# A change to a kernel

A Trainium2 kernel in raw Bass. Each change is traced through the code before it is run; then its result is given, and at the end why.

## The inputs

From the reference program:

~~~python
kernel_name = 'mk_hybrid_d1_jaxref_r4_4eb8dd'
~~~

The reference program's inputs, by name, type and shape:

~~~text
L0_attn_a_x: float32 [4, 1024, 256]
L0_attn_a_Wq: float32 [256, 256]
L0_attn_a_Wk: float32 [256, 256]
L0_attn_a_Wv: float32 [256, 256]
L0_attn_a_Wo: float32 [256, 256]
L0_attn_b_w_qkv: float32 [768, 256]
L0_attn_b_w_fc: float32 [256, 256]
L0_attn_b_b_fc: float32 [256]
L0_attn_b_gamma: float32 [256]
L0_attn_b_beta: float32 [256]
L0_ffn_norm_scale: float32 [256]
L0_ffn_gate_w: float32 [256, 8]
L0_ffn_gate_b: float32 [8]
L0_ffn_mlp1_w: float32 [8, 256, 1024]
L0_ffn_mlp1_b: float32 [8, 1024]
L0_ffn_mlp2_w: float32 [8, 512, 256]
L0_ffn_mlp2_b: float32 [8, 256]
~~~

## The kernel

This version passes the check below. Parts that the changes do not touch are left out, as marked.

~~~python
from contextlib import ExitStack
import concourse.bass as bass
from concourse import mybir
F32 = mybir.dt.float32
BF16 = mybir.dt.bfloat16
I32 = mybir.dt.int32
ALU = mybir.AluOpType
ACT = mybir.ActivationFunctionType
AX = mybir.AxisListType
P = 128
B, S, D = 4, 1024, 256
T = B * S
NT = T // P
KD = D // P
EPS = 1e-5
H, DK = 16, 16
HG = 4
U = B * H // HG
# ... lines 19 to 26 stand in the diff
KI = I // P
LIMIT, ALPHA = 7.0, 1.702
MT = 2 * T // P + E
SLOTS = MT * P
def paired(eng, count, body, lead=1):
    pairs = count // 2
    for i in range(lead):
        for s in range(2):
            body(2 * i + s, s, i == 0, i == pairs - 1)
    if pairs > lead + 1:
        with eng.Fori(lead, pairs - 1, 1) as i:
            for s in range(2):
# ... lines 39 to 44 stand in the diff
    def sb(self, name, shape, dt=F32):
        return self.ctx.enter_context(self.nc.sbuf_tensor(self.tag + name, shape, dt))
    def ps(self, name, shape, dt=F32):
        return self.ctx.enter_context(self.nc.psum_tensor(self.tag + name, shape, dt))
    def sem(self, name):
        s = self.ctx.enter_context(self.nc.semaphore(self.tag + name))
        if self.spent is not None:
            assert s.num not in [t.num for t in self.spent], "a spent semaphore is used again"
            self.spent.append(s)
        return s
    def pool_dma_sem(self, name):
        return self.whole.enter_context(self.nc.semaphore(self.tag + name))
def project_qkv(nc, mem, g, x_dram, qk_dram, v_dram):
    CH = T // 512
# ... lines 59 to 64 left out
    part = mem.sb("part", [P, 2, 3, 512], BF16)
    rest = mem.sb("rest", [P, 2, 512])
    vpad = mem.sb("vpad", [P, 2, 4, H, PAD])
# ... lines 68 to 71 left out
    w_in = mem.sem("w_in")
    x_in = [mem.sem(f"x_in{s}") for s in range(2)]
    stats_done, mv_done, std_done, rstd_done = (mem.sem(s) for s in ("stats_d", "mv_d", "std_d", "rstd_d"))
    n_done, t_done, nT0_done, nT1_done = (mem.sem(s) for s in ("n_d", "t_d", "nT0_d", "nT1_d"))
    qk_done, hi_done, rest_done, mid_done, lo_done = (mem.sem(s) for s in ("qk_d", "hi_d", "rest_d", "mid_d", "lo_d"))
    v0_done, v1_done, v0_copied, v1_copied = (mem.sem(s) for s in ("v0_d", "v1_d", "v0_c", "v1_c"))
    pad_done = mem.sem("pad_d")
    part_out = [mem.pool_dma_sem(f"part_out{s}") for s in range(2)]
    v_out = [mem.pool_dma_sem(f"v_out{s}") for s in range(2)]
    with nc.Block() as block:
        @block.sync
        def _(sp):
            for m, w in enumerate((g["WqT"], g["WkT"], g["WvT"])):
                sp.dma_start(w3[:, m], w.rearrange("(k p) n -> p k n", p=P)).then_inc(w_in, 16)
            def step(c, s, first, last):
                if not first:
                    sp.wait_ge(x_in[s], 8 * (c - s))
                sp.dma_start(g["X"][:, bass.ds(c * 4, 4), :],
                             x_dram[bass.ds(c * 512, 512), :].rearrange("(t p) d -> p t d", p=P)
                             ).then_inc(x_in[s], 16)
            paired(sp, CH, step)
        @block.gpsimd
        def _(pool):
            pool.memset(vpad[:, :, :, :, DK:PAD], 0.0).then_inc(pad_done, 1)
            pool.wait_ge(pad_done, 1)
            pool.memset(vpad[:, :, :, :, DK:DK + 1], 1.0).then_inc(pad_done, 1)
            def step(c, s, first, last):
                for m in range(4):
                    slot = m % 2
                    pool.wait_ge(mid_done, 4 * c + m + 1)
                    pool.tensor_tensor(part[:, slot, 2], rest[:, slot], part[:, slot, 1],
# ... lines 103 to 110 stand in the diff
                    pool.dma_start(v_dram[bass.ds(2 * (c - s) + hg, 1), s * 512:(s + 1) * 512, :]
                                   .rearrange("u (t p) d -> p (u t) d", p=P),
                                   vpad[:, s, :, hg * 4:hg * 4 + 4, :].rearrange("p t h d -> p t (h d)")
                                   ).then_inc(v_out[s], 16)
            paired(pool, CH, step)
            for s in range(2):
                pool.wait_ge(part_out[s], 48 * 2 * CH)
                pool.wait_ge(v_out[s], 64 * CH // 2)
        @block.scalar
        def _(act):
# ... lines 121 to 124 left out
            def step(c, s, first, last):
                act.wait_ge(t_done, c + 1)
                act.copy(nT[:, s, 1, :], p_t[:, 1, :]).then_inc(nT1_done, 1)
                for m in range(4):
                    slot = m % 2
                    act.wait_ge(qk_done, 4 * c + m + 1)
                    if not (first and s == 0 and m < 2):
                        act.wait_ge(part_out[slot], 96 * c + 48 * (m // 2))
                    act.copy(part[:, slot, 0], p_qk[:, slot, :]).then_inc(hi_done, 1)
                    act.wait_ge(rest_done, 4 * c + m + 1)
                    act.copy(part[:, slot, 1], rest[:, slot]).then_inc(mid_done, 1)
# ... lines 136 to 145 left out
        def _(dve):
            def statistics(c, s):
                for t in range(4):
                    last = dve.bn_stats(stats[:, t, :], tile_of(g["X"], c * 4 + t))
# ... lines 150 to 160 left out
                    last = dve.tensor_scalar(n[:, s, t, :], tile_of(g["X"], c * 4 + t), mv[:, s, t, 0:1],
                                             rstd[:, s, t:t + 1], ALU.subtract, ALU.mult)
# ... lines 163 to 169 left out
            def step(c, s, first, last):
                more = not (last and s == 1)
# ... lines 172 to 177 left out
                for m in range(4):
                    slot = m % 2
# ... lines 180 to 201 left out
        def _(pe):
            pe.wait_ge(w_in, 48)
            def step(c, s, first, last):
# ... lines 205 to 208 left out
                for k in range(KD):
                    for t in range(4):
                        mm = pe.transpose(p_t[:, k, t * P:(t + 1) * P], n[:, s, t, k * P:(k + 1) * P], g["ident"][:, :])
                mm.then_inc(t_done, 1)
                pe.wait_ge(nT0_done, c + 1)
                pe.wait_ge(nT1_done, c + 1)
                for m in range(4):
                    if not (first and s == 0 and m < 2):
                        pe.wait_ge(rest_done, 4 * c + m - 1)
                    for k in range(KD):
                        mm = pe.matmul(p_qk[:, m % 2, :], w3[:, m // 2, k, (m % 2) * P:(m % 2 + 1) * P],
                                       nT[:, s, k, :], start=(k == 0), stop=(k == KD - 1))
                    mm.then_inc(qk_done, 1)
                for half, (copied, done) in enumerate(((v0_copied, v0_done), (v1_copied, v1_done))):
                    if not (first and s == 0):
                        pe.wait_ge(copied, c)
                    for t in range(2):
                        for k in range(KD):
                            mm = pe.matmul(p_v[:, half, t, :], nT[:, s, k, (2 * half + t) * P:(2 * half + t + 1) * P],
# ... lines 228 to 233 stand in the diff
        hs = (2 * pair, 2 * pair + 1)
        for qb in range(2):
            w = (qb + 1) * P
            items.append(([(h, qb, 0, w, j * w) for j, h in enumerate(hs)], hs, w, qb))
        for qb in range(2, QB):
            for h in hs:
                w = min((qb + 1) * P, 512)
                items.append(([(h, qb, 0, w, 0)], (h,), w, qb))
        for qb in range(4, QB):
            w = (qb - 3) * P
            if w <= 2 * P:
                items.append(([(h, qb, 512, w, j * w) for j, h in enumerate(hs)], hs, w, qb + 4))
# ... lines 246 to 287 stand in the diff
            def max_rows(u, s):
# ... lines 289 to 308 stand in the diff
            def step(u, s, first, last):
                for kb in range(QB):
                    pool.wait_ge(exp_done, NS * u + ends[kb])
                    diag = Pt[:, kb % 2, :, kb * P:(kb + 1) * P]
                    pool.nop(nofuse=True)
                    pool.affine_select(out=diag, in_=diag, compare_op=ALU.is_ge, fill=0.0, base=0,
                                       pattern=[[0, HG], [1, P]], channel_multiplier=-1).then_inc(mask_done, 1)
            paired(pool, U, step)
        @block.scalar
        def _(act):
            def copy_out(u, c):
                act.wait_ge(pv_done, QB * u + (4 if c == 0 else QB))
                if not (isinstance(u, int) and u == 0):
                    act.wait_ge(o_out[c], 16 * u)
                act.copy(OT[:, c, :], p_o[:, c, :]).then_inc(o_copied[c], 1)
            def store(u, c):
                act.wait_ge(o_copied[c], u + 1)
                act.dma_start(o_dram[bass.ds(u, 1), :, c * 512:(c + 1) * 512].rearrange("u p t -> (u p) t"),
                              OT[:, c, :]).then_inc(o_out[c], 16)
            def step(u, s, first, last):
                for i, (kb, h) in enumerate(steps):
                    act.wait_ge(st_done, NS * u + i + 1)
                    if not (first and s == 0 and kb < 2):
                        act.wait_ge(pv_done, QB * u + kb - 1)
                    ring = p_st[:, i % 2]
                    if kb < 4:
                        out = Pt[:, kb % 2, h, kb * P:S]
                        inp = ring.rearrange("p a b -> p (a b)")[:, kb * P:S]
                    else:
                        out = Pt[:, kb % 2, h:h + 2, kb * P:S]
                        inp = ring[:, :, kb * P - 512:512]
                    act.activation(out, inp, ACT.Exp, scale=DK ** -0.5).then_inc(exp_done, 1)
# ... lines 341 to 344 left out
                    if i == ends[4]:
                        copy_out(u, 0)
                    if i == ends[4] + 1:
                        store(u, 0)
            paired(act, U, step)
            copy_out(U - 1, 1)
            store(U - 1, 1)
            for c in range(2):
# ... lines 353 to 365 stand in the diff
                dve.wait_ge(mx_step, 4 * u + 2)
                dve.scalar_tensor_tensor(out=mrest[:, :, :], in0=mx[:, :, 0:8], scalar=-1.0, in1=mpart[:, 0],
                                         op0=ALU.mult, op1=ALU.subtract).then_inc(mx_step, 1)
                dve.wait_ge(mx_step, 4 * u + 3)
# ... lines 370 to 394 stand in the diff
                    diagonal = k0 + kw == (qb + 1) * P
                    mm = pe.matmul(out, Qst[0:ROWS, s, h, qb * P:(qb + 1) * P], Kst[0:ROWS, s, h, k0:k0 + kw],
                                   start=True, stop=True, skip_group_check=True)
                    if diagonal:
# ... lines 399 to 411 stand in the diff
                else:
                    spans = [(h + j, j, kb * P - 512, 512) for j in range(2)]
                for hh, bank, a, b in spans:
                    q0 = a + (512 * bank if kb < 4 else 512)
# ... lines 416 to 461 stand in the diff
    W = HG * P
    Ot = mem.sb("Ot", [P, 2, HG, P])
    rec = mem.sb("rec", [P, 2, H])
    On = mem.sb("On", [P, 2, D])
    OnT = mem.sb("OnT", [P, 2, D])
    wo = mem.sb("wo", [P, KD, D])
    p_r = mem.ps("p_r", [P, 2, W])
    p_t = mem.ps("p_t", [P, 2, 512])
    p_x = mem.ps("p_x", [P, 2, 512])
    w_in = mem.sem("w_in")
    o_in = [mem.sem(f"o_in{s}") for s in range(2)]
    rows_done, rec_done, on_done, onT_done, t_done, px_done, x_done, st_done = (
        mem.sem(s) for s in ("rows_d", "rec_d", "on_d", "onT_d", "t_d", "px_d", "x_d", "st_d"))
    with nc.Block() as block:
        @block.sync
        def _(sp):
            sp.dma_start(wo[:, :, :], g["WoT"].rearrange("(k p) n -> p k n", p=P)).then_inc(w_in, 16)
            def step(j, s, first, last):
                if not first:
                    sp.wait_ge(rows_done, j - 1)
                src = o_dram[bass.ds((j // QB) * HG, HG), :, bass.ds((j % QB) * P, P)]
                sp.dma_start(Ot[:, s], src.rearrange("u p t -> p u t")).then_inc(o_in[s], 16)
            paired(sp, NT, step)
        @block.tensor
        def _(pe):
            pe.wait_ge(w_in, 16)
            def finish(j, s, first):
                pe.wait_ge(on_done, j + 1)
                for k in range(KD):
                    mm = pe.transpose(p_t[:, s, k * P:(k + 1) * P], On[:, s, k * P:(k + 1) * P], g["ident"][:, :])
                mm.then_inc(t_done, 1)
                pe.wait_ge(onT_done, j + 1)
                for k in range(KD):
                    mm = pe.matmul(p_x[:, s, 0:D], OnT[:, s, k * P:(k + 1) * P], wo[:, k, :],
                                   start=(k == 0), stop=(k == KD - 1))
                mm.then_inc(px_done, 1)
            def step(j, s, first, last):
                pe.wait_ge(o_in[s], 8 * (j - s) + 16)
                if not first:
                    pe.wait_ge(on_done, j - 1)
                for u in range(HG):
                    mm = pe.transpose(p_r[:, s, u * P:(u + 1) * P], Ot[:, s, u, :], g["ident"][:, :])
                mm.then_inc(rows_done, 1)
                if not (first and s == 0):
                    finish(j - 1, 1 - s, first)
# ... lines 507 to 510 left out
            def step(j, s, first, last):
                act.wait_ge(t_done, j + 1)
                act.copy(OnT[:, s, :], p_t[:, s, 0:D]).then_inc(onT_done, 1)
            paired(act, NT, step)
        @block.vector
        def _(dve):
            def add(j, s):
                dve.wait_ge(px_done, j + 1)
                x = tile_of(g["X"], j)
                dve.tensor_tensor(x, p_x[:, s, 0:D], x, ALU.add).then_inc(x_done, 1)
            def step(j, s, first, last):
                if not first:
                    dve.wait_ge(x_done, j - 1)
                dve.wait_ge(rows_done, j + 1)
                rows = p_r[:, s, :].rearrange("p (h c) -> p h c", c=PAD)
                dve.reciprocal(rec[:, s, :], rows[:, :, DK]).then_inc(rec_done, 1)
                if not first:
                    dve.bn_stats(tile_of(g["st6"], j - 2), tile_of(g["X"], j - 2))
                dve.wait_ge(rec_done, j + 1)
                dve.tensor_tensor(On[:, s, :].rearrange("p (h d) -> p h d", d=DK), rows[:, :, 0:DK],
                                  rec[:, s, :].unsqueeze(2).to_broadcast([P, H, DK]), ALU.mult).then_inc(on_done, 1)
                if not (first and s == 0):
                    add(j - 1, 1 - s)
# ... lines 534 to 542 left out
def route(nc, mem, g, xs_dram):
# ... lines 544 to 553 left out
    work = mem.sb("work", [P, NT, E])
# ... lines 555 to 566 left out
    c_in, chain, roots, n_done, t_done, added, tp_done, tT_done, l_done = (
        mem.sem(s) for s in ("c_in", "chain", "roots", "n_d", "t_d", "added", "tp_d", "tT_d", "l_d"))
    diff_done, exp_done, picks_done, counts_done, slots_done = (
        mem.sem(s) for s in ("diff_d", "exp_d", "picks_d", "cnt_d", "slots_d"))
    scattered = mem.pool_dma_sem("scattered")
    with nc.Block() as block:
# ... lines 573 to 582 left out
            def step(j, s, first, last):
                act.wait_ge(tp_done, j + 1)
                act.copy(tT[:, s, :], p_t[:, s, 0:D]).then_inc(tT_done, 1)
# ... lines 586 to 589 left out
        def _(dve):
            count = [0]
            def link(ins):
                count[0] += 1
                ins.then_inc(chain, 1)
                dve.wait_ge(chain, count[0])
# ... lines 596 to 603 left out
            def step(j, s, first, last):
                if not first:
                    dve.wait_ge(added, j - 1)
                    dve.wait_ge(tp_done, j - 1)
                dve.tensor_scalar(n[:, s, :], tile_of(g["X"], j), g["mv"][:, bass.ds(j, 1), 0],
                                  inv[:, 0, bass.ds(j, 1)], ALU.subtract, ALU.mult).then_inc(n_done, 1)
                dve.wait_ge(n_done, j + 1)
                dve.scalar_tensor_tensor(out=t[:, s, :], in0=n[:, s, :], scalar=inv[:, 1, bass.ds(j, 1)],
                                         in1=srep[:, :], op0=ALU.mult, op1=ALU.mult).then_inc(t_done, 1)
# ... lines 613 to 651 left out
            for r in range(2):
                link(dve.tensor_tensor(work[:, :, :], oh[r][:, :, :], cum[:, :, :].rearrange("p e i -> p i e"), ALU.mult))
                link(dve.tensor_reduce(fslot[:, 0:NT], work[:, :, :], AX.X, ALU.add))
                dve.tensor_copy(g["slot"][:, r, :], fslot[:, 0:NT]).then_inc(slots_done, 1)
# ... lines 656 to 660 left out
        def _(pe):
            pe.wait_ge(c_in, 48)
            def logits(j, s):
                pe.wait_ge(tT_done, j + 1)
                for k in range(KD):
                    mm = pe.matmul(p_l[:, bass.ds(E * j, E)], tT[:, s, k * P:(k + 1) * P], gw[:, k, :],
                                   start=(k == 0), stop=(k == KD - 1), skip_group_check=True)
                mm.then_inc(l_done, 1)
            def step(j, s, first, last):
                pe.wait_ge(t_done, j + 1)
                if not first:
                    pe.wait_ge(tT_done, j - 1)
                for k in range(KD):
                    mm = pe.transpose(p_t[:, s, k * P:(k + 1) * P],
                                      t[:, s, k * P:(k + 1) * P], g["ident"][:, :])
                mm.then_inc(tp_done, 1)
                if not (first and s == 0):
                    logits(j - 1, 1 - s)
# ... lines 679 to 686 left out
            def step(j, s, first, last):
                pool.wait_ge(t_done, j + 1)
                x = tile_of(g["X"], j)
                pool.tensor_tensor(x, x, n[:, s, :], ALU.add)
                pool.tensor_copy(tile_of(g["R"], j), t[:, s, :]).then_inc(added, 1)
# ... lines 692 to 700 left out
def experts(nc, mem, g, xs_dram, ys_dram):
# ... lines 702 to 714 left out
    xs_in = [mem.sem(f"xs_in{s}") for s in range(2)]
    y_out = [mem.sem(f"y_out{s}") for s in range(2)]
    tp_done, tT_done, g_done, l_done, glu_done, sig_done, lin_done, prod_done, hid_done, hp_done, hT_done, py_done, y_done = (
        mem.sem(s) for s in ("tp_d", "tT_d", "g_d", "l_d", "glu_d", "sig_d", "lin_d", "prod_d", "hid_d", "hp_d",
                             "hT_d", "py_d", "y_d"))
    with nc.Block() as block:
        @block.sync
        def _(sp):
            def store(j, s):
                sp.wait_ge(y_done, j + 1)
                sp.dma_start(ys_dram[bass.ds(j * P, P), :], y[:, s, :]).then_inc(y_out[s], 16)
            def step(j, s, first, last):
                if not (isinstance(j, int) and j < 2):
                    sp.wait_ge(tp_done, j - 1)
                sp.dma_start(xs[:, s, :], xs_dram[bass.ds(j * P, P), :]).then_inc(xs_in[s], 16)
                if not (isinstance(j, int) and j < 4):
                    store(j - 4, s)
# ... lines 732 to 737 left out
        def _(pe):
            pe.wait_ge(g["w_in"], 2 * 16 * E)
            def rows(j, s, first):
# ... lines 741 to 743 left out
                for k in range(KD):
                    mm = pe.transpose(p_t[:, k * P:(k + 1) * P], xs[:, s, k * P:(k + 1) * P], g["ident"][:, :])
                mm.then_inc(tp_done, 1)
            def up(j, s, e, half, bank, done, read, first):
# ... lines 748 to 753 left out
                pe.matmul(bank[:, s, :], g["pick_e"][:, bass.ds(e, 1), :].rearrange("p a n -> p (a n)"),
                          g["b1"][:, cols], start=False, stop=True).then_inc(done, 1)
            def hidden_rows(j, s, first):
# ... lines 757 to 759 left out
                for k in range(KI):
                    mm = pe.transpose(p_h[:, k * P:(k + 1) * P], hid[:, s, k * P:(k + 1) * P], g["ident"][:, :])
                mm.then_inc(hp_done, 1)
# ... lines 763 to 773 left out
            def step(j, s, first, last):
                e = pe.value_load(g["expert"][0:1, bass.ds(j, 1)], min_val=0, max_val=E - 1)
                pe.wait_ge(tT_done, j + 1)
                if not (last and s == 1):
                    rows(j + 1, 1 - s, False)
                up(j, s, e, 0, p_g, g_done, glu_done, first)
                if not (first and s == 0):
                    hidden_rows(j - 1, 1 - s, first)
                up(j, s, e, 1, p_l, l_done, lin_done, first)
                if not (first and s == 0):
                    down(j - 1, 1 - s, first)
# ... lines 785 to 803 left out
            def step(j, s, first, last):
                if not (last and s == 1):
                    rows(j + 1, 1 - s, first and s == 0)
                act.wait_ge(glu_done, j + 1)
                if not first:
                    act.wait_ge(hid_done, j - 1)
                act.activation(sig[:, s, :], glu[:, s, :], ACT.Sigmoid, scale=ALPHA).then_inc(sig_done, 1)
                if not (first and s == 0):
                    hidden(j - 1, 1 - s, first)
                    result(j - 1, 1 - s, first)
# ... lines 814 to 818 left out
            def step(j, s, first, last):
                dve.wait_ge(g_done, j + 1)
                dve.tensor_scalar(glu[:, s, :], p_g[:, s, :], LIMIT, None, ALU.min).then_inc(glu_done, 1)
                dve.wait_ge(l_done, j + 1)
                dve.tensor_scalar(lin[:, s, :], p_l[:, s, :], LIMIT, -LIMIT, ALU.min, ALU.max).then_inc(lin_done, 1)
                dve.wait_ge(lin_done, j + 1)
                dve.scalar_tensor_tensor(out=lin[:, s, :], in0=lin[:, s, :], scalar=1.0, in1=glu[:, s, :],
                                         op0=ALU.add, op1=ALU.mult).then_inc(prod_done, 1)
                dve.wait_ge(prod_done, j + 1)
                dve.wait_ge(sig_done, j + 1)
                if not first:
                    dve.wait_ge(hp_done, j - 1)
                dve.tensor_tensor(hid[:, s, :], lin[:, s, :], sig[:, s, :], ALU.mult).then_inc(hid_done, 1)
            paired(dve, MT, step)
def combine(nc, mem, g, ys_dram, out=None):
# ... lines 834 to 837 left out
    half_done, x_done, st_done, stored = (mem.sem(s) for s in ("half_d", "x_d", "st_d", "stored"))
# ... lines 839 to 871 left out
def attend_b(nc, mem, g, spent):
    SCALE = D ** -0.5
    before = list(spent)
# ... lines 875 to 893 left out
    c_in, ww_done, ww_read, std_done, inv_done, n_done, nb_done, all_done = (
        mem.sem(s) for s in ("c_in", "ww_d", "ww_r", "std_d", "inv_d", "n_d", "nb_d", "all_d"))
    w_done = mem.sem("w_d")
    w_read = [mem.sem(f"w_r{s}") for s in range(2)]
    ns_done, rep_done, pv_done, vs_done = (mem.sem(s) for s in ("ns_d", "rep_d", "pv_d", "vs_d"))
    s_done, m_done, nm_done, e_done, r_done, t_done, h_done, st_done = (
        mem.sem(s) for s in ("s_d", "m_d", "nm_d", "e_d", "r_d", "t_d", "h_d", "st_d"))
# ... lines 901 to 906 left out
    with nc.Block() as block:
# ... lines 908 to 917 left out
        def _(pool):
            pool.wait_ge(c_in, 80)
            def body(b, first):
                pool.wait_ge(n_done, b + 1)
                pool.wait_ge(w_done, IT * b + 4)
                for t in range(QB):
                    last = pool.tensor_tensor(n[:, t, :], n[:, t, :], bias[:, :], ALU.add)
                last.then_inc(nb_done, 1)
            batches(pool, body)
        @block.scalar
        def _(act):
            act.activation(std[:, :], g["mv"][:, :, 1], ACT.Sqrt, bias=g["eps"][:, :]).then_inc(std_done, 1)
            def body(b, first):
                for i in range(0, IT, 2):
                    act.wait_ge(w_done, IT * b + i + 1)
                    act.copy(target(i), p_w[:, 0, :]).then_inc(w_read[0], 1)
                for q in range(QB):
                    s = q % 2
                    if not (first and q < 2):
                        act.wait_ge(t_done, QB * b + q - 1)
                    act.wait_ge(nm_done, QB * b + q + 1)
                    scores = p_s[:, s].rearrange("p a b -> p (a b)")
                    act.activation(scores, scores, ACT.Exp, scale=SCALE, bias=small[:, s, 1:2],
                                   accum_out=small[:, s, 2:3]).then_inc(e_done, 1)
            batches(act, body)
        @block.vector
        def _(dve):
# ... lines 945 to 951 left out
            def body(b, first):
# ... lines 953 to 956 left out
                    last = dve.tensor_scalar(n[:, t, :], tile_of(g["X"], j), g["mv"][:, bass.ds(j, 1), 0],
                                             inv[:, bass.ds(j, 1)], ALU.subtract, ALU.mult)
# ... lines 959 to 986 left out
                dve.wait_ge(pv_done, b + 1)
# ... lines 988 to 1011 left out
        def _(pe):
            pe.wait_ge(c_in, 80)
            for i in range(2):
                if i:
                    pe.wait_ge(ww_read, 2)
                for k in range(KD):
                    for e in range(KD):
                        lhs = wn[e][:, 2 * i, k * P:(k + 1) * P]
                        rhs = wn[e][:, 1, :] if i == 0 else wfT[:, e, 0:D]
                        mm = pe.matmul(p_w[:, k, 0:D], lhs, rhs, start=(e == 0), stop=(e == KD - 1))
                    mm.then_inc(ww_done, 1)
            pe.wait_ge(ww_read, 4)
            def body(b, first):
# ... lines 1025 to 1028 left out
                for i in range(4):
                    free(i)
                    k, half = i // 2, i % 2
                    for t in range(4):
                        mm = pe.transpose(p_w[:, i % 2, t * P:(t + 1) * P], n[:, 4 * half + t, k * P:(k + 1) * P],
                                          g["ident"][:, :])
                    mm.then_inc(w_done, 1)
                for i in range(4, IT):
                    free(i)
                    ko, half = (i - 4) // 2, i % 2
                    for k in range(KD):
                        mm = pe.matmul(p_w[:, i % 2, :], Mw[:, k, ko * P:(ko + 1) * P], nT[:, k, half * 512:(half + 1) * 512],
                                       start=(k == 0), stop=(k == KD - 1))
                    mm.then_inc(w_done, 1)
                for s in range(2):
                    pe.wait_ge(w_read[s], IT // 2 * (b + 1))
                for q in range(QB):
                    if not (first and q < 2):
                        pe.wait_ge(e_done, QB * b + q - 1)
                    for half in range(2):
                        for k in range(KD):
                            mm = pe.matmul(p_s[:, q % 2, half, :], gT[:, k, q * P:(q + 1) * P],
                                           nT[:, k, half * 512:(half + 1) * 512], start=(k == 0), stop=(k == KD - 1))
                    mm.then_inc(s_done, 1)
                    if q == 0:
# ... lines 1054 to 1056 left out
                        for k in range(KD):
                            mm = pe.matmul(p_v[:, 0:D], nsum_rep[:, k, :], Nw[:, k, :], start=(k == 0), stop=(k == KD - 1))
                        mm.then_inc(pv_done, 1)
            batches(pe, body)
def add_b(nc, mem, g):
# ... lines 1062 to 1066 left out
    c_in, std_done, inv_done, a_done, scaled, shifted, x_done, st_done = (
        mem.sem(s) for s in ("c_in", "std_d", "inv_d", "a_d", "scaled", "shifted", "x_d", "st_d"))
# ... lines 1069 to 1079 left out
            def step(j, s, first, last):
                x = tile_of(g["X"], j)
                pool.tensor_tensor(x, x, bet[:, :], ALU.add).then_inc(shifted, 1)
                pool.wait_ge(a_done, j + 1)
                pool.tensor_tensor(a[:, s, :], a[:, s, :], gam[:, :], ALU.mult).then_inc(scaled, 1)
# ... lines 1085 to 1091 left out
                x = tile_of(g["X"], j)
# ... lines 1093 to 1095 left out
            def step(j, s, first, last):
                if not first:
                    dve.wait_ge(x_done, j - 1)
                dve.tensor_scalar(a[:, s, :], tile_of(g["R"], j), g["mv2"][:, bass.ds(j, 1), 0], inv[:, bass.ds(j, 1)],
                                  ALU.subtract, ALU.mult).then_inc(a_done, 1)
                if not first:
                    dve.bn_stats(tile_of(g["st6"], j - 2), tile_of(g["X"], j - 2))
                if not (first and s == 0):
                    finish(j - 1, 1 - s)
# ... lines 1105 to 1113 left out
def constants(nc, mem, g, xs_dram):
    g["ident"] = mem.sb("ident", [P, P])
    g["identb"] = mem.sb("identb", [P, P], BF16)
    g["maskb"] = mem.sb("maskb", [P, P], BF16)
    g["before"] = mem.sb("before", [P, P], BF16)
# ... lines 1119 to 1124 left out
    set_done, = (mem.sem(s) for s in ("set_d",))
    g["zeroed"] = mem.sem("zeroed")
# ... lines 1127 to 1152 left out
def expert_weights(nc, mem, g):
# ... lines 1154 to 1158 left out
    g["w_in"] = mem.sem("w_in")
def split_biases(nc, mem, g):
# ... lines 1161 to 1166 left out
    part = mem.sb("part", [P, 3])
    zero, b_in, sel, chain = (mem.sem(s) for s in ("zero", "b_in", "sel", "chain"))
    with nc.Block() as block:
# ... lines 1170 to 1181 left out
        def _(pool):
            pool.memset(raw[:, :], 0.0).then_inc(zero, 1)
            pool.memset(part[:, :], 1.0).then_inc(sel, 1)
# ... lines 1185 to 1189 left out
            pool.affine_select(out=part[:, :], in_=part[:, :], compare_op=ALU.is_ge, fill=0.0, base=E - 1,
# ... lines 1191 to 1197 left out
        def _(dve):
            count = [0]
            def link(ins):
                count[0] += 1
                ins.then_inc(chain, 1)
                dve.wait_ge(chain, count[0])
# ... lines 1204 to 1208 left out
            link(dve.tensor_tensor(r[:, :], r[:, :], mid[:, :], ALU.subtract))
            link(dve.tensor_scalar(out[:, :], hi[:, :], part[:, 0:1], None, ALU.mult))
            link(dve.scalar_tensor_tensor(out=out[:, :], in0=mid[:, :], scalar=part[:, 1:2], in1=out[:, :],
                                          op0=ALU.mult, op1=ALU.add))
            link(dve.scalar_tensor_tensor(out=out[:, :], in0=r[:, :], scalar=part[:, 2:3], in1=out[:, :],
                                          op0=ALU.mult, op1=ALU.add))
            link(dve.tensor_copy(g["b1"][:, :], out[:, 0:2 * I]))
# ... lines 1216 to 1222 stand in the diff
    ys_dram = nc.dram_tensor("slot_results", [SLOTS, D], F32).ap()
    with ExitStack() as whole:
        keep = Mem(nc, whole)
        g["X"] = keep.sb("X", [P, NT, D])
        g["R"] = keep.sb("R", [P, NT, D])
        g["st6"] = keep.sb("st6", [P, NT, 6])
        g["mv"] = keep.sb("mv_all", [P, NT, 2])
        g["mv2"] = keep.sb("mv2_all", [P, NT, 2])
        g["w"] = keep.sb("w", [P, 2, NT])
        g["slot"] = keep.sb("slot", [P, 2, NT], I32)
        g["expert"] = keep.sb("expert", [P, MT], I32)
        constants(nc, keep, g, xs_dram)
        spent = []
        def phase(f, tag, *args, **kw):
            with ExitStack() as own:
                f(nc, Mem(nc, own, tag, spent, whole), g, *args, **kw)
        phase(project_qkv, "a1_", a["x"], qk_dram, v_dram)
        phase(attend_a, "a2_", qk_dram, v_dram, o_dram)
# ... lines 1241 to 1250 left out
        phase(attend_b, "b_", spent)
# ... lines 1252 to 1257 left out
def save(nc, mem, g, out):
    stored = mem.sem("dbg_stored")
    with nc.Block() as block:
        @block.sync
        def _(sp):
            sp.dma_start(out.rearrange("(t p) d -> p t d", p=P), g["X"][:, :, :]).then_inc(stored, 16)
            sp.wait_ge(stored, 16)
def laid_out(inputs):
# ... lines 1266 to 1276 stand in the diff
        "mlp1": c(m1.reshape(E, D, I, 2).transpose(0, 1, 3, 2).reshape(E, D, 2 * I)),
        "mlp1_b": c(b1.reshape(E, I, 2).transpose(0, 2, 1).reshape(E, 2 * I)),
        "mlp2": c(v["ffn_mlp2_w"]), "mlp2_b": v["ffn_mlp2_b"],
    }
def kernel(**inputs):
    import concourse.bacc as bacc
    from concourse.bass_utils import run_bass_kernel_spmd
    nc = bacc.Bacc("TRN2", target_bir_lowering=False, num_devices=1)
    arrays = laid_out(inputs)
    aps = {k: nc.dram_tensor(f"in_{k}", a.shape, mybir.dt.from_np(a.dtype), kind="ExternalInput").ap()
           for k, a in arrays.items()}
    out = nc.dram_tensor("out", (T, D), F32, kind="ExternalOutput").ap()
    program(nc, aps, out)
    r = run_bass_kernel_spmd(nc, [{f"in_{k}": a for k, a in arrays.items()}], core_ids=[0])
    return r.results[0]["out"].reshape(B, S, D)
~~~

## The check

Each version is built for the chip and then run in the instruction-level simulator with its race detector on. The run must end, and the outputs must be finite and agree with the reference within bounds. A version can fail by a data race, a semaphore race, a deadlock, NaN or inf, wrong values, a read of memory that it has not written, or a refusal by the build. The simulator fills memory that was never written with NaN and refuses most reads of bytes that still belong to an earlier tile.

## Change 1, to the kernel above

~~~diff
--- before.py
+++ after.py
@@ -19,8 +19,9 @@
 QB = S // P
 PAD = 32
 NEG = -1e30
-Q_PART = (0, 0, 1, 0, 2, 1)
-K_PART = (0, 1, 0, 2, 0, 1)
+Q_PART = (0, 0, 0, 1, 1, 2)
+K_PART = (0, 1, 2, 0, 1, 0)
+Q_RUNS = ((0, 0, 3), (3, 1, 2), (5, 2, 1))
 ROWS = len(Q_PART) * DK
 MROWS = 3
 E, I = 8, 512
@@ -39,6 +40,14 @@
                 body(2 * i + s, s, False, False)
     for s in range(2):
         body(count - 2 + s, s, False, True)
+def rotating(eng, body):
+    for u in range(2):
+        body(u, u % 3)
+    with eng.Fori(0, (U - 4) // 3, 1) as i:
+        for s in range(3):
+            body(3 * i + (2 + s), (2 + s) % 3)
+    for u in range(U - 2, U):
+        body(u, u % 3)
 class Mem:
     def __init__(self, nc, ctx, tag="", spent=None, whole=None):
         self.nc, self.ctx, self.tag, self.spent, self.whole = nc, ctx, tag, spent, whole
@@ -103,8 +112,9 @@
                                        ALU.subtract).then_inc(lo_done, 1)
                     pool.wait_ge(lo_done, 4 * c + m + 1)
                     for r in range(3):
-                        dst = qk_dram[r, m // 2, bass.ds(2 * (c - s) + 2 * (m % 2), 2), :, s * 512:(s + 1) * 512]
-                        pool.dma_start(dst.rearrange("u r t -> (u r) t"), part[:, slot, r]).then_inc(part_out[slot], 16)
+                        dst = qk_dram[m // 2, bass.ds(2 * (c - s) + 2 * (m % 2), 2), r * DK:(r + 1) * DK, :,
+                                      s * 512:(s + 1) * 512]
+                        pool.dma_start(dst.rearrange("u d h t -> u (d h) t"), part[:, slot, r]).then_inc(part_out[slot], 16)
                 pool.wait_ge(v0_copied, c + 1)
                 pool.wait_ge(v1_copied, c + 1)
                 for hg in range(HG):
@@ -228,6 +238,7 @@
                                            w3[:, 2, k, :], start=(k == 0), stop=(k == KD - 1))
                     mm.then_inc(done, 1)
             paired(pe, CH, step)
+MT_ITEM = 2
 def sn_items():
     items = []
     for pair in range(HG // 2):
@@ -246,42 +257,49 @@
             else:
                 for h in hs:
                     items.append(([(h, qb, 512, w, 0)], (h,), w, qb + 4))
+    narrow = next(i for i, it in enumerate(items) if i > 2 and len(it[0]) * it[2] <= 2 * P)
+    items.insert(MT_ITEM, items.pop(narrow))
     return items
 def attend_a(nc, mem, g, qk_dram, v_dram, o_dram):
     items = sn_items()
-    NI = len(items) + 1
+    NI = len(items)
+    AHEAD = 14
     steps = [(kb, h) for kb in range(4) for h in range(HG)] + [(kb, h) for kb in range(4, QB) for h in (0, 2)]
     NS = len(steps)
     ends = [max(i for i, st in enumerate(steps) if st[0] == kb) + 1 for kb in range(QB)]
-    Kst = mem.sb("Kst", [P, 2, HG, S], BF16)
-    Qst = mem.sb("Qst", [P, 2, HG, S], BF16)
-    Vst = mem.sb("Vst", [P, 2, QB, P])
+    LOADS = 16 * 2 * len(Q_RUNS)
+    Kst = mem.sb("Kst", [P, 3, HG, S], BF16)
+    Qst = mem.sb("Qst", [P, 3, HG, S], BF16)
+    Vst = mem.sb("Vst", [P, 3, QB, P])
     Pt = mem.sb("Pt", [P, 2, HG, S])
     OT = mem.sb("OT", [P, 2, 512])
     mx = mem.sb("mx", [P, HG, 12])
     mrest = mem.sb("mrest", [P, HG, QB])
     mpart = mem.sb("mpart", [P, MROWS, HG, QB], BF16)
-    mT = mem.sb("mT", [MROWS * HG * QB, 2, P], BF16)
+    mT = mem.sb("mT", [MROWS * HG * QB, P], BF16)
     p_st = mem.ps("p_st", [P, 2, 2, 512])
     p_sn = mem.ps("p_sn", [P, 2, 512])
     p_o = mem.ps("p_o", [P, 2, 512])
-    kq_in = [mem.sem(f"kq_in{pair}") for pair in range(2)]
-    v_in, m_in, ones_done = (mem.sem(s) for s in ("v_in", "m_in", "ones_d"))
-    sn_done, sn_read, mx_step, mT_done = (mem.sem(s) for s in ("sn_d", "sn_r", "mx_step", "mT_d"))
-    mp_done = mem.sem("mp_d")
+    p_mT = p_sn[0:MROWS * HG * QB, MT_ITEM % 2, 2 * P:2 * P + P // 2].bitcast(BF16)
+    kq_in, v_in, m_in, ones_done = (mem.sem(s) for s in ("kq_in", "v_in", "m_in", "ones_d"))
+    sn_done, sn_read, mx_step, mp_done = (mem.sem(s) for s in ("sn_d", "sn_r", "mx_step", "mp_d"))
+    mr_done, mT_done = (mem.sem(s) for s in ("mr_d", "mT_d"))
     st_done, exp_done, mask_done, pv_done = (mem.sem(s) for s in ("st_d", "exp_d", "mask_d", "pv_d"))
     o_copied = [mem.sem(f"o_c{c}") for c in range(2)]
     o_out = [mem.sem(f"o_out{c}") for c in range(2)]
+    def is_first(u):
+        return isinstance(u, int) and u == 0
     with nc.Block() as block:
         @block.sync
         def _(sp):
             def load(u, s):
-                for pair in range(2):
-                    for c in range(len(Q_PART)):
-                        for dst, which, r in ((Kst, 1, K_PART[c]), (Qst, 0, Q_PART[c])):
-                            src = qk_dram[r, which, bass.ds(u, 1), pair * 32:(pair + 1) * 32, :]
-                            sp.dma_start(dst[c * DK:(c + 1) * DK, s, 2 * pair:2 * pair + 2, :],
-                                         src.rearrange("u (h d) t -> d (u h) t", d=DK)).then_inc(kq_in[pair], 16)
+                for c, r, n in Q_RUNS:
+                    k_part = qk_dram[1, bass.ds(u, 1), 0:n * DK, :, :].rearrange("u p h t -> p (u h t)")
+                    q_part = qk_dram[0, bass.ds(u, 1), r * DK:(r + 1) * DK, :, :].rearrange("u d h t -> u d (h t)")
+                    sp.dma_start(Kst[c * DK:(c + n) * DK, s, :, :].rearrange("p h t -> p (h t)"), k_part
+                                 ).then_inc(kq_in, 16)
+                    sp.dma_start(Qst[c * DK:(c + n) * DK, s, :, :].rearrange("p h t -> p (h t)"),
+                                 q_part.broadcast_to([n, DK, HG * S])).then_inc(kq_in, 16)
             def load_v(u, s):
                 sp.dma_start(Vst[:, s], v_dram[bass.ds(u, 1), :, :].rearrange("u (k p) d -> p (u k) d", p=P)
                              ).then_inc(v_in, 16)
@@ -289,20 +307,28 @@
                 sp.wait_ge(mT_done, u + 1)
                 for r in range(MROWS):
                     sp.dma_start(Qst[ROWS + r:ROWS + r + 1, s, :, :].rearrange("p h (q t) -> p (h q) t", t=P),
-                                 mT[r * HG * QB:(r + 1) * HG * QB, s, :]).then_inc(m_in, 16)
+                                 mT[r * HG * QB:(r + 1) * HG * QB, :]).then_inc(m_in, 16)
             load(0, 0)
+            sp.wait_ge(kq_in, LOADS)
+            load(1, 1)
             load_v(0, 0)
             max_rows(0, 0)
-            def step(u, s, first, last):
-                if not (last and s == 1):
-                    if not (first and s == 0):
+            sp.wait_ge(v_in, 16)
+            load_v(1, 1)
+            def step(u, s):
+                if not (isinstance(u, int) and u >= U - 2):
+                    if is_first(u):
+                        sp.wait_ge(kq_in, LOADS * 2)
+                    else:
                         sp.wait_ge(st_done, NS * u)
-                    load(u + 1, 1 - s)
-                    if not (first and s == 0):
+                    load(u + 2, (s + 2) % 3)
+                    if not is_first(u):
                         sp.wait_ge(pv_done, QB * u)
-                    load_v(u + 1, 1 - s)
-                    max_rows(u + 1, 1 - s)
-            paired(sp, U, step)
+                    sp.wait_ge(v_in, 16 * (u + 2))
+                    load_v(u + 2, (s + 2) % 3)
+                if not (isinstance(u, int) and u == U - 1):
+                    max_rows(u + 1, (s + 1) % 3)
+            rotating(sp, step)
         @block.gpsimd
         def _(pool):
             pool.memset(Kst[ROWS:P, :, :, :], 1.0).then_inc(ones_done, 1)
@@ -353,13 +379,18 @@
                 act.wait_ge(o_out[c], 16 * U)
         @block.vector
         def _(dve):
-            def maxima(u, s, first):
+            def maxima_row(u):
+                dve.wait_ge(mr_done, u + 1)
+                dve.tensor_copy(mT[:, :], p_mT).then_inc(mT_done, 1)
+            def maxima(u, s):
                 for k, (_, hs, w, place) in enumerate(items):
                     dve.wait_ge(sn_done, NI * u + k + 1)
                     dve.tensor_reduce(mx[:, hs[0]:hs[-1] + 1, place],
                                       p_sn[:, k % 2, 0:w * len(hs)].rearrange("p (h w) -> p h w", w=w),
                                       AX.X, ALU.max).then_inc(sn_read, 1)
-                dve.wait_ge(sn_read, len(items) * (u + 1))
+                    if k == MT_ITEM and not is_first(u):
+                        maxima_row(u - 1)
+                dve.wait_ge(sn_read, NI * (u + 1))
                 dve.tensor_tensor(mx[:, :, 4:8], mx[:, :, 4:8], mx[:, :, 8:12], ALU.max).then_inc(mx_step, 1)
                 dve.wait_ge(mx_step, 4 * u + 1)
                 dve.tensor_scalar(mpart[:, 0], mx[:, :, 0:8], -1.0, None, ALU.mult).then_inc(mx_step, 1)
@@ -370,25 +401,17 @@
                 dve.tensor_copy(mpart[:, 1], mrest[:, :, :]).then_inc(mx_step, 1)
                 dve.wait_ge(mx_step, 4 * u + 4)
                 dve.tensor_tensor(mpart[:, 2], mrest[:, :, :], mpart[:, 1], ALU.subtract).then_inc(mp_done, 1)
-                dve.wait_ge(sn_done, NI * u + NI)
-                if not first:
-                    dve.wait_ge(m_in, 48 * (u - 1))
-                dve.tensor_copy(mT[:, s, :], p_sn[0:MROWS * HG * QB, 0, :].bitcast(BF16)[:, 0:P]
-                                ).then_inc(mT_done, 1)
-            maxima(0, 0, True)
-            def step(u, s, first, last):
-                if not (last and s == 1):
-                    maxima(u + 1, 1 - s, first and s == 0)
-            paired(dve, U, step)
+            rotating(dve, maxima)
+            maxima_row(U - 1)
         @block.tensor
         def _(pe):
-            def scores_by_query(u, s, k, first):
+            def scores_by_query(u, s, k):
                 segments, hs, w, place = items[k]
-                if k == 0 or k == len(items) // 2:
-                    pe.wait_ge(kq_in[k * 2 // len(items)], 192 * (u + 1))
-                if k >= 2:
-                    pe.wait_ge(sn_read, len(items) * u + k - 1)
-                elif not first:
+                if k == 0:
+                    pe.wait_ge(kq_in, LOADS * (u + 1))
+                if k >= 2 or not is_first(u):
+                    pe.wait_ge(sn_read, NI * u + k - 1)
+                if k == MT_ITEM + 2 and not is_first(u):
                     pe.wait_ge(mT_done, u)
                 for h, qb, k0, kw, col in segments:
                     out = p_sn[:, k % 2, col:col + kw]
@@ -399,13 +422,15 @@
                         mm = pe.matmul(p_sn[:, k % 2, col + kw - P:col + kw], g["identb"][:, :], g["maskb"][:, :],
                                        start=False, stop=True, skip_group_check=True)
                 mm.then_inc(sn_done, 1)
-            def maxima_by_row(u, s):
+                if k == MT_ITEM and not is_first(u):
+                    maxima_by_row(u - 1)
+            def maxima_by_row(u):
                 pe.wait_ge(mp_done, u + 1)
-                pe.transpose(p_sn[0:MROWS * HG * QB, 0, :].bitcast(BF16)[:, 0:P],
-                             mpart[:, :, :, :].rearrange("p r h q -> p (r h q)"), g["identb"][:, :]).then_inc(sn_done, 1)
-            def scores_by_key(u, s, i, first):
+                pe.transpose(p_mT, mpart[:, :, :, :].rearrange("p r h q -> p (r h q)"),
+                             g["identb"][:, :]).then_inc(mr_done, 1)
+            def scores_by_key(u, s, i):
                 kb, h = steps[i]
-                if not (first and s == 0 and i < 2):
+                if not (is_first(u) and i < 2):
                     pe.wait_ge(exp_done, NS * u + i - 1)
                 if kb < 4:
                     spans = [(h, 0, kb * P, 512), (h, 1, 0, 512)]
@@ -416,46 +441,59 @@
                     mm = pe.matmul(p_st[:, i % 2, bank, a:b], Kst[0:ROWS + MROWS, s, hh, kb * P:(kb + 1) * P],
                                    Qst[0:ROWS + MROWS, s, hh, q0:q0 + b - a], start=True, stop=True)
                 mm.then_inc(st_done, 1)
-            def values(u, s, kb, first):
-                pe.wait_ge(mask_done, QB * u + kb + 1)
-                if kb == 0:
+            def values(u, s, kb, c):
+                if c == kb // 4:
+                    pe.wait_ge(mask_done, QB * u + kb + 1)
+                if kb == 0 and c == 0:
                     pe.wait_ge(v_in, 16 * (u + 1))
-                    if not first:
+                    if not is_first(u):
                         pe.wait_ge(o_copied[0], u)
                         pe.wait_ge(o_copied[1], u)
-                for c in range(2):
-                    if kb >= 4 * (c + 1):
-                        continue
-                    a = max(kb * P - 512 * c, 0)
-                    for h in range(HG):
-                        mm = pe.matmul(p_o[PAD * h:PAD * (h + 1), c, a:512], Vst[:, s, kb, PAD * h:PAD * (h + 1)],
-                                       Pt[:, kb % 2, h, 512 * c + a:512 * (c + 1)],
-                                       start=(kb == 0), stop=(kb == 4 * c + 3))
-                mm.then_inc(pv_done, 1)
+                a = max(kb * P - 512 * c, 0)
+                for h in range(HG):
+                    mm = pe.matmul(p_o[PAD * h:PAD * (h + 1), c, a:512], Vst[:, s, kb, PAD * h:PAD * (h + 1)],
+                                   Pt[:, kb % 2, h, 512 * c + a:512 * (c + 1)],
+                                   start=(kb == 0), stop=(kb == 4 * c + 3))
+                if c == 1:
+                    mm.then_inc(pv_done, 1)
+            work = []
+            for i, (kb, h) in enumerate(steps):
+                work.append(("scores", i, None, (QB - kb) * (1 if kb < 4 else 2)))
+                if i + 1 == ends[0]:
+                    work += [("values", QB - 1, c, HG * 1) for c in range(1, 2)]
+                elif i + 1 in ends:
+                    work += [("values", kb - 1, c, HG * (4 - max(kb - 1 - 4 * c, 0))) for c in range((kb - 1) // 4, 2)]
+            total = sum(w[-1] for w in work)
             pe.wait_ge(ones_done, 1)
-            for k in range(len(items)):
-                scores_by_query(0, 0, k, True)
-            maxima_by_row(0, 0)
-            start, end = ends[0], ends[4]
-            def step(u, s, first, last):
+            for k in range(NI):
+                scores_by_query(0, 0, k)
+            for k in range(AHEAD):
+                scores_by_query(1, 1, k)
+            def step(u, s):
                 pe.wait_ge(m_in, 48 * (u + 1))
-                done = 0
-                more = not (last and s == 1)
-                for i, (kb, h) in enumerate(steps):
-                    scores_by_key(u, s, i, first)
-                    if more and i >= start:
-                        want = min(len(items), len(items) * (i + 1 - start) // (end - start))
-                        while done < want:
-                            scores_by_query(u + 1, 1 - s, done, False)
-                            done += 1
-                    if i + 1 == ends[0] and not (first and s == 0):
-                        values(u - 1, 1 - s, QB - 1, False)
-                    if i + 1 in ends and kb >= 1:
-                        values(u, s, kb - 1, first and s == 0)
-                    if more and i + 1 == ends[5]:
-                        maxima_by_row(u + 1, 1 - s)
-            paired(pe, U, step)
-            values(U - 1, 1, QB - 1, False)
+                done = spent = 0
+                left = U - 1 - u if isinstance(u, int) else U
+                count = NI if left >= 2 else NI - AHEAD if left == 1 else 0
+                for kind, i, c, cost in work:
+                    if kind == "scores":
+                        scores_by_key(u, s, i)
+                    elif i < QB - 1:
+                        values(u, s, i, c)
+                    elif not is_first(u):
+                        values(u - 1, (s + 2) % 3, i, c)
+                    spent += cost
+                    while done < min(count, NI * spent // total):
+                        k = AHEAD + done
+                        if k < NI:
+                            scores_by_query(u + 1, (s + 1) % 3, k)
+                        else:
+                            scores_by_query(u + 2, (s + 2) % 3, k - NI)
+                        done += 1
+                    if left == 1 and done == count:
+                        maxima_by_row(u + 1)
+                        left = 0
+            rotating(pe, step)
+            values(U - 1, (U - 1) % 3, QB - 1, 1)
 def tile_of(t, j):
     return t[:, bass.ds(j, 1), :].rearrange("p a d -> p (a d)")
 def project_out(nc, mem, g, o_dram):
@@ -1216,7 +1254,7 @@
             link(dve.tensor_copy(g["b2"][:, :], out[:, 2 * I:W]))
 def program(nc, a, out, stop=99):
     g = dict(a)
-    qk_dram = nc.dram_tensor("qk_parts", [3, 2, U, HG * DK, S], BF16).ap()
+    qk_dram = nc.dram_tensor("qk_parts", [2, U, 3 * DK, HG, S], BF16).ap()
     v_dram = nc.dram_tensor("v_padded", [U, S, HG * PAD], F32).ap()
     o_dram = nc.dram_tensor("o_rows", [U, P, S], F32).ap()
     xs_dram = nc.dram_tensor("slot_rows", [SLOTS, D], F32).ap()
@@ -1266,11 +1304,13 @@
     import numpy as np
     v = {k.split("_", 1)[1]: np.asarray(a) for k, a in inputs.items()}
     c = np.ascontiguousarray
+    def by_dim(w):
+        return c(w.reshape(D, D // (HG * DK), HG, DK).transpose(0, 1, 3, 2).reshape(D, D))
     m1 = v["ffn_mlp1_w"]
     b1 = v["ffn_mlp1_b"]
     return {
         "x": v["attn_a_x"].reshape(T, D),
-        "WqT": c(v["attn_a_Wq"].T), "WkT": c(v["attn_a_Wk"].T), "WvT": c(v["attn_a_Wv"].T), "WoT": c(v["attn_a_Wo"].T),
+        "WqT": by_dim(v["attn_a_Wq"].T), "WkT": by_dim(v["attn_a_Wk"].T), "WvT": c(v["attn_a_Wv"].T), "WoT": c(v["attn_a_Wo"].T),
         "w_qkv": c(v["attn_b_w_qkv"]), "w_fcT": c(v["attn_b_w_fc"].T),
         "b_fc": v["attn_b_b_fc"], "gamma": v["attn_b_gamma"], "beta": v["attn_b_beta"],
         "scale": v["ffn_norm_scale"], "gate_w": v["ffn_gate_w"], "gate_b": v["ffn_gate_b"],
~~~

### Trace

1. The hunks, in order.
   - Q_PART and K_PART are permuted and Q_RUNS is new.
   - `rotating` is a new driver over three slots.
   - project_qkv stores `qk_dram` in a [2, U, 48, HG, S] layout.
   - `sn_items` moves one narrow item to index 2.
   - attend_a: Kst/Qst/Vst get three slots, mT becomes single, and p_mT lies inside p_sn. `kq_in` becomes one semaphore and `mr_done` is new.
   - The SP loads are rewritten, and DVE gets `maxima_row` with its `m_in` wait removed.
   - PE runs queries AHEAD=14 items early and splits `values` by c.
   - program and laid_out change the DRAM shape and permute Wq and Wk.

2. `rotating`, U=16: trips 0 and 1, then Fori over 4 gives u=2..13, then 14 and 15. The literal slots are (2+s)%3 = 2,0,1. For u=13 (i=3, s=2) that is slot 1 = 13%3. The tail gives 14→2 and 15→0. All 16 trips have consistent slots.

3. Layout. `by_dim` turns columns (group, h, d) into (group, d, h), and partition p of `part` is then u·64+d·4+h. The destination "u d h t -> u (d h) t" is [2,64,512], matching those 128 rows. Run (0,0,3) pairs K parts 0,1,2 with Q 0,0,0; (3,1,2) pairs K 0,1 with Q 1,1; (5,2,1) pairs K 0 with Q 2. These equal K_PART and Q_PART. The Q source is [n,16,4096] against a destination [16n,4096], with equal counts and order; the mT DMA in the working kernel likewise pairs [32,128] with [1,32,128]. In "p (u h t)" u has size 1, so the merge is harmless. The addresses hold.

4. Can a load overwrite a live slot? At step u SP waits `st_done, NS * u` and loads u+2 into the slot of u-1. NS=24. For u=1, st_done 24 means all key scores of u=0 finished, and the query matmuls of u=0 precede them on PE, whose matmuls the Trainium skill's tensor engine page says complete in program order. For Vst, `pv_done, QB * u` covers values(u-1,7), issued in step u. Both slots are free.

5. Are increments mixed on one semaphore? LOADS=96. load(1) follows kq_in≥96, and load(2) follows 192. For u≥1, PE waits LOADS*(u+1) for item 0 of u+1 inside step u-1 (done≥27 of 40), before the last st_done of that step, so load(u+2) follows the complete load(u+1). v_in is waited at 16(u+2) before each new load. The wait for m_in≥48(u+1) opens PE step u, and the transpose of u+1, which leads to the next three DMAs, comes later in that step. Each threshold has one meaning.

6. mT is single and DVE lost its wait on m_in. Could it overwrite rows still being read? maxima_row(u) needs `mr_done, u + 1`; for u≥1 that transpose is issued in step u-1 after PE waited m_in≥48u, so the DMAs of u-1 have read mT. Closed transitively.

7. Deadlock. Preamble: 40 items of u=0, then 14 of u=1; at item 2 of u=1 PE waits mp_done 1, which DVE reaches after 40 reductions. DVE then reduces item 2, waits mr_done 1 and copies mT. Item 4 waits mT_done 1. SP's max_rows(0) needs that same mT_done 1, then PE step 0 gets m_in 48. A middle step 5: SP issues load(7) before its pv wait, PE reaches item 0 of 7 late in the step, and its item 2 leads to mT_done 7 for max_rows(6). Step 14 has left=1, 26 items, then maxima_by_row(15); the final maxima_row(15) is met. No cycle appears.

8. values: pv_done is incremented only for c==1, eight times per u. kb=0..3 do c=0 then c=1, so pv_done 8u+4 still covers bank 0's last write for copy_out(u,0). values(u-1,7,1) follows ends[0], before kb=1's exponentials need it. The accumulation flags are unchanged.

9. The item list: each pair gives 2+12+2+4=20, so NI=40. `narrow` is index 14 (qb=4, two segments of 128, 256 columns). At index 2 it uses p_sn bank 0, columns 0..255. p_mT uses bank 0, columns 256..319, partitions 0..95. The bytes are disjoint and the bf16 transpose output is bf16. Item 4, the next in bank 0, waits sn_read for item 2 and mT_done. Nothing overwrites bytes early.

10. Is the bank itself exclusive? PE at k=2 of u≥1: `mm.then_inc(sn_done)`, then `maxima_by_row(u - 1)`, which waits only `mp_done, u` and writes bank 0. DVE at k=2 waits `sn_done, NI*u+3` and runs `tensor_reduce` over bank 0, columns 0..255, all 128 partitions. mp_done u was raised by DVE's last instruction of maxima(u-1). PE at k=2 has already waited sn_read ≥ 40u+1, that is, item 0 of u is reduced, so mp_done u is normally already there. For u=1: sn_done 43 starts the reduction while the transpose is next in PE's queue with its wait met. No sn_read 40u+3 stands between them. The transpose and the reduction touch bank 0, quadrants 0 to 2, unordered. The Trainium skill's PSUM page states that a TensorE write with a VectorE read in one bank and quadrant collides even at disjoint columns, and that guarding must be per bank and quadrant.

11. Did the removed code avoid this? There the transpose waited mp_done of its own u, after all reductions of p_sn, and later items waited mT_done. The new placement lost that: mp_done of u-1 says nothing about item 2 of u. The reverse side, DVE's copy of p_mT against PE item 3, is bank 1 and clean, and item 4 waits mT_done. The final transpose of u=15 waits mp_done 16, after all reductions, and is clean too.

12. Space: Kst and Qst grow 8 KiB each and Vst 4 KiB. The attend_a tensors come to about 96 KiB beside X and R at 64 KiB; other kept tensors are partly left out, but this is far from 208 KiB.

13. Weighing: rotation, loads, semaphores and layout close. The one open place is the transpose into bank 0 beside the reduction of item 2, met first at u=1 and repeated each iteration with overlapping timing. Bytes are disjoint, so a purely byte-based detector would let it go, but a bank-based one would report it. The forecast is a PSUM bank conflict.

Verdict before the run: it fails with a data race (chance of passing: 35 in 100).

### Result

The version failed with a data race.

~~~text
PsumBankConflict: PSUM bank conflict (core 0): DVE READ(a2_p_sn) and the earlier PE WRITE(a2_p_sn) both use PSUM bank 4, partitions 0-31, and nothing orders them: the earlier instruction is PE instruction #285 and engine DVE is only synchronized with PE instructions through #284.
Prior Instruction I-3421 :  PE Matmult wait:S[a2_mp_d]>=1 out=[dt.bfloat16@a2_p_sn_set+512:[[2048, 96], [1, 128]]] in=[dt.bfloat16@identb_set:[[128, 128], [1, 128]], dt.bfloat16@a2_mpart_set:[[96, 128], [1, 96]]] start_tensor_calc=True stop_tensor_calc=True is_transpose=True tile_size=(128, 128) tile_position=(0, 0)  update:S[a2_mr_d]++1
Current Instruction I-2438 : DVE TensorReduce wait:S[a2_sn_d]>=43 out=[dt.float32@a2_mx_set+8:[[48, 128], [12, 2]]] in=[dt.float32@a2_p_sn_set:[[1024, 128], [128, 2], [1, 128]]] op=AluOpType.max axis=AxisListType.X  update:S[a2_sn_r]++1
~~~

## Trying a fix

Step 10 found it: for `u` = 1, PE instruction #285, the transpose gated by `a2_mp_d` at 1, writes bank 4 unordered with the DVE reduction gated by `a2_sn_d` at 43. A repair must make that transpose wait for `sn_read` at `NI * u + MT_ITEM + 1`.

~~~diff
--- before.py
+++ after.py
@@ -424,4 +424,5 @@
                 mm.then_inc(sn_done, 1)
                 if k == MT_ITEM and not is_first(u):
+                    pe.wait_ge(sn_read, NI * u + MT_ITEM + 1)
                     maxima_by_row(u - 1)
             def maxima_by_row(u):
~~~

For `u` = 1 the added wait is for 43, the count that item 2's reduction raises, so the transpose follows it. That reduction needs only `sn_done`, already raised, so no cycle forms. Item 3 uses the other bank, and item 4 still waits for `mT_done`. The last transpose follows all reductions through `mp_done`. The next `sn_read` increment follows the new wait. The remaining risk is a later fault, in the rotating slots or the values, which the early stop hid. Chance of passing: 84 in 100.

The patched version passed the check.

The patched version passed, though it was not run on a chip. The wait cures the fault, and the later fault that the forecast feared did not appear. What is given up is overlap: PE now holds the transpose and item 3 until item 2's reduction ends. "A repair must make that transpose wait for `sn_read`" is too strong: holding that reduction until the transpose completes would also order the two.

## Why change 1 failed

The deciding rule is from the Trainium skill's PSUM page: a TensorE write and a VectorE access to one bank × quadrant need ordering, whatever the columns. Before the change, the transpose waited for the `mp_done` of its own `u`, which followed every reduction of that `u`, and the items of the next `u` came only after it. After the change the transpose of `u - 1` has the same wait but is issued behind item 2 of `u`, whose reduction that wait does not cover.

On a chip the harm comes whenever the two overlap: that page measured PSUM_COLLISION and wrong read data even at disjoint columns.

The trace in hindsight. The forecast was right. Step 10 decided it: no wait orders the transpose against the reduction of item 2.

Step 5 is false at "PE waits LOADS*(u+1) for item 0 of u+1". The function waits `LOADS * (u + 1)` on its own argument, so for u+1 the value is 96(u+2). That is exactly loads 0 to u+1, and it is what closes the doubt; the quoted value would cover only loads through u.

The result settles the doubt in step 13 whether the detector works by bank. The patched version, under the same check, reported nothing on the loads, layout and slot rotation of steps 2 to 8, and its patch leaves those lines as traced.

To carry over. When two engines access one PSUM bank × quadrant, as where a transpose is parked in spare columns of a bank that another engine reads, check that a semaphore wait on one side or the other orders the two accesses; disjoint columns do not suffice.
